# Fast path of the cross-attention kernel: softmax offset and bound, value-column layout, and the turning and normalising of outputs

A Trainium2 kernel in raw Bass, reviewed for correctness before it was run.

## The reference

~~~python
import numpy as np
import jax
import jax.numpy as jnp
def _softmax(x, axis=-1):
    return jax.nn.softmax(x, axis=axis)
def _gelu(x):
    return jax.nn.gelu(x, approximate=True)
def _silu(x):
    return jax.nn.silu(x)
def _sigmoid(x):
    return jax.nn.sigmoid(x)
def _layernorm(x, axis=-1, eps=1e-05):
    m = jnp.mean(x, axis=axis, keepdims=True)
    v = jnp.var(x, axis=axis, keepdims=True)
    return (x - m) / jnp.sqrt(v + eps)
def _scatter_add(tgt, idx, src, axis=0):
    return tgt.at[idx].add(src)
def _segment_sum(src, seg, n):
    return jax.ops.segment_sum(src, seg, n)
kernel_name = 'mk_xattn_seq_d1_seqx_r8_1af5b7'
def setup_inputs(seed: int=0):
    np.random.seed(seed)
    _w = jnp.asarray
    def _rec_inputs():
        import jax
        import jax.numpy as jnp
        _rk = jax.random.key(seed)
        x = -0.0002928 + 1 * jax.random.normal(jax.random.fold_in(_rk, 1), (16, 100, 128), jnp.float32)
        _lenS = 100 - jax.random.randint(jax.random.fold_in(_rk, 7), (16,), 0, max(1, 100 // 4) + 1, jnp.int32)
        _lenS2 = 1444 - jax.random.randint(jax.random.fold_in(_rk, 8), (16,), 0, max(1, 1444 // 4) + 1, jnp.int32)
        _ctx_1024P = jax.random.normal(jax.random.fold_in(_rk, 11), (16, 16, 128), jnp.float32)
        _ctx_1024c = jax.random.dirichlet(jax.random.fold_in(_rk, 511), 0.3 * jnp.ones((16,), jnp.float32), (16, 1444))
        _ctx_1024t = jnp.einsum('bsk,bkd->bsd', _ctx_1024c, _ctx_1024P)
        _ctx_1024t = _ctx_1024t * jax.lax.rsqrt(jnp.mean(jnp.square(_ctx_1024t)) + 1e-12) * 0.953939
        ctx_1024 = -1.39393e-06 + 0.999914 * (_ctx_1024t + 0.3 * jax.random.normal(jax.random.fold_in(_rk, 611), (16, 1444, 128), jnp.float32))
        return (x, ctx_1024)
    x, ctx_1024 = _rec_inputs()
    def _L0_xattn_setup():
        import jax, jax.numpy as jnp
        import numpy as np
        NUM_HEADS = 16
        NEG = jnp.float32(-2 ** 32 + 1)
        key = jax.random.key(seed)
        ks = jax.random.split(key, 6)
        B, S, D = (2, 256, 128)
        init = (2.0 / (D + D)) ** 0.5
        return {'queries': jax.random.normal(ks[0], (B, S, D), jnp.float32), 'keys': jax.random.normal(ks[1], (B, S, D), jnp.float32), 'values': jax.random.normal(ks[2], (B, S, D), jnp.float32), 'Wq': jax.random.normal(ks[3], (D, D), jnp.float32) * init, 'bq': jnp.zeros((D,), jnp.float32), 'Wk': jax.random.normal(ks[4], (D, D), jnp.float32) * init, 'bk': jnp.zeros((D,), jnp.float32), 'Wv': jax.random.normal(ks[5], (D, D), jnp.float32) * init, 'bv': jnp.zeros((D,), jnp.float32)}
    _L0_xattn_all = _L0_xattn_setup()
    _L0_xattn_in = {k: v for k, v in _L0_xattn_all.items() if k in ('Wq', 'bq', 'Wk', 'bk', 'Wv', 'bv')}
    del _L0_xattn_all
    return {'x': x, 'ctx_1024': ctx_1024, 'L0_xattn_Wq': _L0_xattn_in['Wq'], 'L0_xattn_bq': _L0_xattn_in['bq'], 'L0_xattn_Wk': _L0_xattn_in['Wk'], 'L0_xattn_bk': _L0_xattn_in['bk'], 'L0_xattn_Wv': _L0_xattn_in['Wv'], 'L0_xattn_bv': _L0_xattn_in['bv']}
def reference(x, ctx_1024, L0_xattn_Wq, L0_xattn_bq, L0_xattn_Wk, L0_xattn_bk, L0_xattn_Wv, L0_xattn_bv):
    import jax
    import jax.numpy as jnp
    def _L0_xattn_ref(queries, keys, values, Wq, bq, Wk, bk, Wv, bv):
        import jax, jax.numpy as jnp
        import numpy as np
        NUM_HEADS = 16
        NEG = jnp.float32(-2 ** 32 + 1)
        H = NUM_HEADS
        B, Sq, D = queries.shape
        Sk = keys.shape[1]
        dh = D // H
        Q = jax.nn.relu(queries @ Wq + bq)
        K = jax.nn.relu(keys @ Wk + bk)
        V = jax.nn.relu(values @ Wv + bv)
        Qh = Q.reshape(B, Sq, H, dh).transpose(2, 0, 1, 3)
        Kh = K.reshape(B, Sk, H, dh).transpose(2, 0, 1, 3)
        Vh = V.reshape(B, Sk, H, dh).transpose(2, 0, 1, 3)
        scale = jnp.float32(1.0 / dh ** 0.5)
        scores = jnp.einsum('hbqd,hbkd->hbqk', Qh, Kh) * scale
        key_mask = jnp.sign(jnp.abs(jnp.sum(jax.lax.stop_gradient(keys), axis=-1)))
        scores = jnp.where(key_mask[None, :, None, :] == 0.0, NEG, scores)
        attn = jax.nn.softmax(scores, axis=-1)
        q_mask = jnp.sign(jnp.abs(jnp.sum(jax.lax.stop_gradient(queries), axis=-1)))
        attn = attn * q_mask[None, :, :, None]
        out = jnp.einsum('hbqk,hbkd->hbqd', attn, Vh)
        out = out.transpose(1, 2, 0, 3).reshape(B, Sq, D)
        return out + queries
    x = _L0_xattn_ref(x, ctx_1024, ctx_1024, L0_xattn_Wq, L0_xattn_bq, L0_xattn_Wk, L0_xattn_bk, L0_xattn_Wv, L0_xattn_bv)
    return x
_drawn_inputs = setup_inputs
def setup_inputs(seed=0):
    import zlib
    import numpy as np
    out = dict(_drawn_inputs(seed))
    spreads = {'L0_xattn_bq': (0.0, 0.8), 'L0_xattn_bk': (0.0, 2.0), 'L0_xattn_bv': (0.0, 0.1)}
    factors = {}
    for name, (base, spread) in spreads.items():
        noise = np.random.default_rng([zlib.crc32(name.encode()), seed]).standard_normal(out[name].shape)
        drawn = base * np.exp(spread * noise) if base else spread * noise
        out[name] = jnp.asarray(drawn.astype(out[name].dtype))
    for name, factor in factors.items():
        out[name] = (out[name] * factor).astype(out[name].dtype)
    return out
~~~

## The kernel before

This version passed the check below.

Parts that the change does not touch are left out, as marked.

~~~python
from contextlib import ExitStack
import concourse.bass as bass
from concourse import mybir
F32 = mybir.dt.float32
F32R = mybir.dt.float32r
I32 = mybir.dt.int32
ALU = mybir.AluOpType
ACT = mybir.ActivationFunctionType
AX = mybir.AxisListType
P = 128
BANK = 512
SLOTS = 4
HEADS = 16
QUAD = 4
PAIR = 2
VCOLS = 32
SCORE_SLOTS = 3
PROB_SLOTS = 4
LEAD = 2
SHIFT = 40.0
BOUND_LIMIT = 100.0
DEN_FLOOR = 1e-30
WARM_UPS = 9
NEG = float(2 ** 32)
def attention(
    nc: bass.Bass,
    x: bass.AP,
    xT: bass.AP,
    ctxT: bass.AP,
    Wq: bass.AP,
# ... lines 31 to 36 left out
):
    B, SQ, D = x.shape
    SK = ctxT.shape[2]
    DH = D // HEADS
    SCALE = 1.0 / DH ** 0.5
    KT = -(-SK // P)
    SKP = KT * P
    QUADS = HEADS // QUAD
    PAIRS = HEADS // PAIR
    HALVES = 2
    HALF_PAIRS = PAIRS // HALVES
    HALF_QUADS = QUADS // HALVES
    UNITS = KT * HALVES
    QCOLS = QUAD * SQ
    PCOLS = PAIR * SQ
    HV = DH + 1
    USED_VCOLS = PAIR * DH + 1
    VW = D + 1
    VGROUP = 3
    VGROUPS = KT // VGROUP
    KCHUNKS = SKP // BANK
    QB = 4
    QGROUPS = B // QB
    assert PAIR == 2 and D == P and DH * QUAD == 32 and VGROUP * VW <= BANK and HALF_PAIRS * VCOLS == P
    assert LEAD * HALF_QUADS == VGROUPS and UNITS % SCORE_SLOTS == 0 and UNITS % PROB_SLOTS == 0 and B % 2 == 0 and B % QB == 0
    assert QB * SQ <= BANK and 2 * QB * SQ <= SK and QGROUPS <= QUADS and QCOLS <= BANK and HALVES * PCOLS <= BANK
    KPIECES = 2
    Q_BANKS = (0, 5, 6, 7)
    K_BANKS = (1, 2, 3)
    V_BANKS = (0, 1, 2, 3)
    Q_SPREAD_BANK = 4
    K_SPREAD_BANKS = (4, 5, 6, 7)
    REPLICAS = SLOTS * QUADS
    Q_HIGH_AT, Q_LOW_AT, K_HIGH_AT, K_LOW_AT, SELECTOR_SLOTS = 0, 2, 6, 7, 11
    ctx = ExitStack()
    with ctx:
        def sb(name, shape, dt=F32):
            return ctx.enter_context(nc.sbuf_tensor(name, shape, dt))
        def sem(name):
            return ctx.enter_context(nc.semaphore(name))
        wq_sb = sb("wq_sb", [P, D])
        wk_sb = sb("wk_sb", [P, D])
        wv_sb = sb("wv_sb", [P, VW])
        bq_sb = sb("bq_sb", [P, 1])
        bk_sb = sb("bk_sb", [P, 1])
        bv_sb = sb("bv_sb", [P, D])
        ident = sb("ident", [P, P])
        blockmask = sb("blockmask", [P, QUAD])
        selectors = sb("selectors", [P, QUADS, SELECTOR_SLOTS, 32], F32R)
        shift_sb = sb("shift_sb", [P, 1])
        unused = sb("unused", [P, 1])
        keyT = sb("keyT", [P, 2, SKP])
        queryT = sb("queryT", [P, B * SQ])
        query_rep = sb("query_rep", [P, QUADS, B * SQ], F32R)
        query_bd = sb("query_bd", [P, 2, QUADS, QCOLS], F32R)
        k_raw = sb("k_raw", [P, SKP])
        k_cent = sb("k_cent", [P, SKP])
        k_high = sb("k_high", [P, SK], F32R)
        k_low = sb("k_low", [P, SK], F32R)
        k_parts = sb("k_parts", [P, 2, QUADS, SKP], F32R)
        k_chunk_max = sb("k_chunk_max", [P, KCHUNKS])
        k_max = sb("k_max", [P, 2])
        v_biased = sb("v_biased", [P, 2, VGROUP, D])
        keep = sb("keep", [P, KT])
        values = sb("values", [P, 2, KT, PAIRS, VCOLS])
        probs = sb("probs", [P, PROB_SLOTS, HALF_QUADS, QCOLS])
        o_sb = sb("o_sb", [P, HALVES * PCOLS])
        inv_den = sb("inv_den", [SQ, HALVES * PAIR, HALF_PAIRS])
        o_norm = sb("o_norm", [SQ, D])
# ... lines 106 to 125 left out
        xT_sb = values[:, 1].rearrange("p a b c -> p (a b c)")[:, 0:B * SQ]
        q_high = k_parts[:, 1, 0:QGROUPS, 0:QB * SQ]
        q_low = k_parts[:, 1, 0:QGROUPS, QB * SQ:2 * QB * SQ]
        psum = ctx.enter_context(nc.psum_tensor("psum", [P, SCORE_SLOTS * HALF_QUADS + 2, BANK], F32))
        scores_ps = psum[:, 0:SCORE_SLOTS * HALF_QUADS, :].rearrange("p (a b) c -> p a b c", b=HALF_QUADS)
        o_ps = psum[:, SCORE_SLOTS * HALF_QUADS, :]
        work_ps = psum[:, SCORE_SLOTS * HALF_QUADS + 1, :]
        first_xT_loaded = sem("first_xT_loaded")
        xT_loaded = sem("xT_loaded")
        wq_loaded = sem("wq_loaded")
        bq_loaded = sem("bq_loaded")
        bk_loaded = sem("bk_loaded")
        wk_loaded = sem("wk_loaded")
        wv_loaded = sem("wv_loaded")
        x_loaded = sem("x_loaded")
        first_keys_loaded = [sem(f"first_keys_loaded{c}") for c in range(KCHUNKS)]
        key_loaded = [sem("even_keys_loaded"), sem("odd_keys_loaded")]
        pads_zeroed = sem("pads_zeroed")
        consts_ready = sem("consts_ready")
        ones_ready = sem("ones_ready")
        table_loaded = sem("table_loaded")
        values_zeroed = sem("values_zeroed")
        ident_ready = sem("ident_ready")
        mask_step = sem("mask_step")
        q_projected = sem("q_projected")
        q_relued = sem("q_relued")
        q_split = sem("q_split")
        selecting = sem("selecting")
# ... lines 154 to 203 left out
        WORKS = KCHUNKS + VGROUPS
        def works_before(b):
            return 0 if isinstance(b, int) and b == 0 else (WORKS + 1) * b - 1
        def pairs_loop(eng, first, last, body):
            with nc.Fori(0, (last - first) // 2, engines=[eng.engine], hint_back_edge=True) as i:
                for k in range(2):
                    body(first + k + 2 * i, (first + k) % 2)
        def general_path(eng, body, after=lambda: None):
            eng.wait_ge(path_chosen, 1)
            passed = eng.value_load(bounded[0:1, 0:1], min_val=0, max_val=B)
# ... lines 214 to 221 left out
        def _(sp):
# ... lines 223 to 248 left out
            for ready, count, source, slots in ((q_relued, 2 * QGROUPS, q_high, (0, 1)), (q_split, 3, q_low, (2, 3))):
                sp.wait_ge(ready, count)
                for t in range(QUADS):
                    for n in slots:
                        sp.dma_start(
                            query_rep[32 * n:32 * n + 32, t, :].rearrange("p (g n) -> p g n", n=QB * SQ).bitcast(F32),
                            source[32 * t:32 * t + 32].bitcast(F32)).then_inc(q_replicated, 16)
            def batch(b, parity, more=True, before=True):
                if more:
                    if before:
                        sp.wait_ge(work_free, works_before(b))
                    else:
                        sp.wait_ge(first_evacuated, KCHUNKS + VGROUPS)
                    load_keys(b + 2, parity)
                if before:
                    sp.wait_ge(scores_ready, UNITS * b)
                else:
                    sp.wait_ge(first_q_selected, 1)
# ... lines 267 to 275 left out
            store(B - 1)
            sp.wait_ge(out_stored, 16 * B)
            def general(b):
                sp.dma_start(keyT[:, 0, 0:SK], row(ctxT, b)).then_inc(g_loaded, 16)
                sp.wait_ge(g_out_made, b + 1)
                sp.dma_start(row(out, b), g_out[:]).then_inc(g_stored, 16)
            general_path(sp, general, lambda: sp.wait_ge(g_stored, 16 * B))
        @block.gpsimd
        def _(pool):
            nc.gpsimd.memset(shift_sb[:], SHIFT).then_inc(consts_ready, 1)
            selected = selectors[:].bitcast(F32)
            nc.gpsimd.memset(selected, 0.0).then_inc(selecting, 1)
            pool.wait_ge(selecting, 1)
            for ones_at in (selected[:, :, 0:2], selected[:, :, 4:7], selected[:, :, 8:9], selected[:, :, 10:11]):
                nc.gpsimd.memset(ones_at, 1.0).then_inc(selecting, 1)
            pool.wait_ge(selecting, 5)
            nc.gpsimd.affine_select(out=selectors[:], in_=selected, compare_op=ALU.is_equal, fill=0.0, base=0,
                                    pattern=[[-32, QUADS], [0, SELECTOR_SLOTS], [-1, 32]], channel_multiplier=1
                                    ).then_inc(selecting, 1)
            nc.gpsimd.memset(blockmask[:], 1.0).then_inc(mask_step, 1)
            pool.wait_ge(mask_step, 1)
            for s in range(SLOTS):
                part = blockmask[32 * s:32 * s + 32, :]
                nc.gpsimd.affine_select(out=part, in_=part, compare_op=ALU.is_ge, fill=0.0, base=0,
                                        pattern=[[-DH, QUAD]], channel_multiplier=1).then_inc(mask_step, 1)
            pool.wait_ge(mask_step, 1 + SLOTS)
            for s in range(SLOTS):
                part = blockmask[32 * s:32 * s + 32, :]
                nc.gpsimd.affine_select(out=part, in_=part, compare_op=ALU.is_ge, fill=0.0, base=DH - 1,
                                        pattern=[[DH, QUAD]], channel_multiplier=-1).then_inc(mask_step, 1)
            pool.wait_ge(mask_step, 1 + 2 * SLOTS)
            nc.gpsimd.memset(keyT[:, :, SK:SKP], 0.0).then_inc(pads_zeroed, 1)
            nc.gpsimd.memset(wv_sb[:, D:VW], 1.0).then_inc(pads_zeroed, 1)
            nc.gpsimd.memset(ident[:], 0.0).then_inc(ident_ready, 1)
            pool.wait_ge(ident_ready, 1)
            nc.gpsimd.affine_select(out=ident[:], in_=ident[:], compare_op=ALU.not_equal, fill=1.0, base=0,
                                    pattern=[[-1, P]], channel_multiplier=1).then_inc(ident_ready, 1)
            pool.wait_ge(ident_ready, 2)
            nc.gpsimd.memset(values[:, 0, :, :, USED_VCOLS:], 0.0).then_inc(values_zeroed, 1)
            nc.gpsimd.memset(k_parts[:, :, :, SK:SKP].bitcast(F32), 0.0).then_inc(pads_zeroed, 1)
            nc.gpsimd.memset(head_sum[:], 1.0).then_inc(selectors_ready, 1)
            pool.wait_ge(selectors_ready, 1)
            nc.gpsimd.affine_select(out=head_sum[:], in_=head_sum[:], compare_op=ALU.is_ge, fill=0.0, base=0,
                                    pattern=[[-DH, HEADS]], channel_multiplier=1).then_inc(selectors_ready, 1)
            pool.wait_ge(selectors_ready, 2)
            nc.gpsimd.affine_select(out=head_sum[:], in_=head_sum[:], compare_op=ALU.is_ge, fill=0.0,
                                    base=DH - 1, pattern=[[DH, HEADS]], channel_multiplier=-1
                                    ).then_inc(selectors_ready, 1)
            pool.wait_ge(q_projected, QGROUPS)
            nc.gpsimd.memset(values[:, 1, :, :, USED_VCOLS:], 0.0).then_inc(values_zeroed, 1)
        @block.scalar
        def _(act):
            act.dma_start(wq_sb[:], Wq).then_inc(wq_loaded, 16)
            act.dma_start(xT_sb[:, 0:QB * SQ].rearrange("p (b q) -> p b q", b=QB), xT[:, 0:QB, :]
                          ).then_inc(first_xT_loaded, 16)
            act.dma_start(bq_sb[:], bq).then_inc(bq_loaded, 16)
            act.dma_start(bk_sb[:], bk).then_inc(bk_loaded, 16)
            act.dma_start(xT_sb[:, QB * SQ:].rearrange("p (b q) -> p b q", q=SQ), xT[:, QB:, :]
                          ).then_inc(xT_loaded, 16)
            def relu_queries(g):
                act.wait_ge(q_projected, g + 1)
                for target in (queryT[:, g * QB * SQ:(g + 1) * QB * SQ], q_high[:, g, :]):
                    nc.scalar.activation(target, psum[:, Q_BANKS[g], 0:QB * SQ], ACT.Relu, bias=bq_sb[:]
                                         ).then_inc(q_relued, 1)
            act.wait_ge(consts_ready, 1)
            nc.scalar.activation(unused[:], shift_sb[:], ACT.Exp).then_inc(table_loaded, 1)
            act.wait_ge(bq_loaded, 16)
            relu_queries(0)
            act.wait_ge(first_q_selected, 1)
            act.wait_ge(mask_step, 1 + 2 * SLOTS)
            for h in range(QUAD):
                nc.scalar.activation(query_bd[:, 0, :, h * SQ:(h + 1) * SQ],
                                     psum[:, Q_SPREAD_BANK, 0:QUADS * SQ].rearrange("p (t q) -> p t q", q=SQ),
                                     ACT.Copy, scale=blockmask[:, h:h + 1]).then_inc(first_q_spread, 1)
            for g in range(1, QGROUPS):
                relu_queries(g)
            for c in range(KCHUNKS):
                end = min((c + 1) * BANK, SK)
                for t in range(QUADS):
                    act.wait_ge(first_k_selected, c * QUADS + t + 1)
                    nc.scalar.activation(k_parts[:, 0, t, c * BANK:end], psum[:, K_SPREAD_BANKS[t], 0:end - c * BANK],
                                         ACT.Copy).then_inc(first_k_spread, 1)
            def batch(b, parity):
                for u in range(UNITS):
                    act.wait_ge(scores_ready, UNITS * b + u + 1)
                    if not isinstance(b, int) or b > 0 or u >= PROB_SLOTS:
                        act.wait_ge(pv_done, UNITS * b + u + 1 - PROB_SLOTS)
                    nc.scalar.activation(probs[:, u % PROB_SLOTS], scores_ps[:, u % SCORE_SLOTS, :, 0:QCOLS],
                                         ACT.Exp, bias=shift_sb[:], scale=SCALE).then_inc(probs_ready, 1)
            batch(0, 0)
            pairs_loop(act, 1, B - 1, batch)
            batch(B - 1, 1)
            def general(b):
                with nc.Fori(0, HEADS, engines=[act.engine]) as h:
                    n = b * HEADS + h
                    act.wait_ge(g_masked, 4 * n + 4)
                    nc.scalar.activation(g_scores[:, 0:SK], g_scores[:, 0:SK], ACT.Exp, bias=g_stat[:, 1:2],
                                         accum_out=g_stat[:, 2:3]).then_inc(g_exped, 1)
            general_path(act, general)
        @block.tensor
        def _(pe):
            def work(index):
                if not isinstance(index, int) or index > 0:
                    pe.wait_ge(work_free, index)
            def project_keys(bank, parity, c, part, parts):
                end = min((c + 1) * BANK, SK)
                step = BANK // parts
                at, to = c * BANK + part * step, min(c * BANK + (part + 1) * step, end)
                return nc.tensor.matmul(bank[:, at - c * BANK:to - c * BANK], wk_sb[:], keyT[:, parity, at:to],
                                        start=True, stop=True)
            def project_values(bank, parity, g, n):
                kt = g * VGROUP + n
                return nc.tensor.matmul(bank[:, n * VW:(n + 1) * VW], keyT[:, parity, kt * P:(kt + 1) * P],
                                        wv_sb[:], start=True, stop=True)
            def turn_outputs():
                for n in range(HALVES * PAIR):
                    own = (n % PAIR) * DH
                    mm = nc.tensor.matmul(
                        work_ps[0:SQ, n * HALF_PAIRS * HV:(n + 1) * HALF_PAIRS * HV], o_sb[:, n * SQ:(n + 1) * SQ],
                        ident[:].rearrange("p (c w) -> p c w", w=VCOLS)[:, :, own:own + HV],
                        start=True, stop=True)
                return mm
            def prepare(b, parity, k, piece, index):
                if k == 0 and piece == 0:
                    pe.wait_ge(key_loaded[parity], 8 * (b - parity) + 16 * parity)
                if piece == 0:
                    work(index)
                if k < KCHUNKS:
                    mm = project_keys(work_ps, parity, k, piece, KPIECES)
                else:
                    mm = project_values(work_ps, parity, k - KCHUNKS, piece)
                if piece == (KPIECES if k < KCHUNKS else VGROUP) - 1:
                    mm.then_inc(work_filled, 1)
            def scores(b, parity, u):
                kt, half = divmod(u, HALVES)
                if isinstance(b, int) and b == 0:
                    if u == 0:
                        pe.wait_ge(first_k_spread, QUADS)
                        pe.wait_ge(first_q_spread, QUAD)
                    elif u == LEAD:
                        pe.wait_ge(first_k_spread, KCHUNKS * QUADS)
# ... lines 417 to 419 left out
                if not isinstance(b, int) or b > 0 or u >= SCORE_SLOTS:
                    pe.wait_ge(probs_ready, UNITS * b + u + 1 - SCORE_SLOTS)
                for n in range(HALF_QUADS):
                    t = half * HALF_QUADS + n
                    mm = nc.tensor.matmul(scores_ps[:, u % SCORE_SLOTS, n, 0:QCOLS],
                                          k_parts[:, parity, t, kt * P:(kt + 1) * P],
                                          query_bd[:, parity, t, :], start=True, stop=True)
                mm.then_inc(scores_ready, 1)
            def value_products(b, parity, u):
                kt, half = divmod(u, HALVES)
                if u == 0:
                    pe.wait_ge(v_ready, (KT + 1) * (b + 1))
                    if not isinstance(b, int) or b > 0:
                        pe.wait_ge(o_copied, b)
                pe.wait_ge(probs_ready, UNITS * b + u + 1)
                for c in range(HALF_PAIRS):
                    n, off = divmod(c * PCOLS, QCOLS)
                    mm = nc.tensor.matmul(
# ... lines 438 to 440 left out
                        start=(u == 0), stop=(kt == KT - 1), skip_group_check=True)
                mm.then_inc(pv_done, 1)
            OUTPUTS = (-1, 0)
            K, V = 0, KCHUNKS
            SIDE_WORK = (
# ... lines 446 to 452 left out
            GROUP = UNITS // len(SIDE_WORK)
            assert GROUP * len(SIDE_WORK) == UNITS and GROUP <= PROB_SLOTS and GROUP + 1 == len(SIDE_WORK[0])
            def batch(b, parity, first=False, last=False):
                used = works_before(b)
                def side_work(steps):
                    nonlocal used
                    for step in steps:
                        k, piece = step
                        if step == OUTPUTS:
                            if not first:
                                work(used)
                                pe.wait_ge(o_copied, b)
                                turn_outputs().then_inc(work_filled, 1)
                                used = used + 1
                        elif not last:
                            prepare(b + 1, 1 - parity, k, piece, used)
                            if piece == (KPIECES if k < KCHUNKS else VGROUP) - 1:
                                used = used + 1
                for group, places in enumerate(SIDE_WORK):
                    side_work(places[0])
                    for n in range(GROUP):
                        u = group * GROUP + n
                        if u + LEAD < UNITS:
                            scores(b, parity, u + LEAD)
                        elif not last:
                            scores(b + 1, 1 - parity, u + LEAD - UNITS)
                        side_work(places[1 + n])
                    if last and group == len(SIDE_WORK) // 2:
                        check_batches(used)
                    if last and group == len(SIDE_WORK) // 2 + 1:
# ... lines 483 to 486 left out
            def check_batches(used):
# ... lines 488 to 492 left out
                nc.tensor.matmul(work_ps[0:B, HEADS:HEADS + 1], kept_keys[:], ones[:, 0:1],
                                 start=True, stop=True).then_inc(checks_summed, 1)
            def count_batches():
                pe.wait_ge(check_step, 4)
                nc.tensor.matmul(work_ps[0:1, 0:1], batch_checks[:, 3:4], ones[0:B, 0:1],
                                 start=True, stop=True).then_inc(checks_summed, 1)
            def project_queries(g):
                nc.tensor.matmul(psum[:, Q_BANKS[g], 0:QB * SQ], wq_sb[:], xT_sb[:, g * QB * SQ:(g + 1) * QB * SQ],
                                 start=True, stop=True).then_inc(q_projected, 1)
            def first_scores(u):
                pe.wait_ge(first_evacuated, KCHUNKS + (u + 1) * HALF_QUADS)
                scores(0, 0, u)
            def select(bank, t, high, low, high_at, low_at):
                nc.tensor.matmul(bank, selectors[:, t, high_at:high_at + SLOTS, :], high, start=True, stop=False)
                return nc.tensor.matmul(bank, selectors[:, t, low_at:low_at + SLOTS, :], low, start=False, stop=True)
            pe.wait_ge(ones_ready, 1)
            for _ in range(WARM_UPS):
                nc.tensor.matmul(psum[:, Q_SPREAD_BANK, 0:P], ones[:], ones[:], start=True, stop=True)
# ... lines 511 to 519 left out
            for t in range(QUADS):
                mm = select(psum[:, Q_SPREAD_BANK, t * SQ:(t + 1) * SQ], t, q_high[:, 0, 0:SQ], q_low[:, 0, 0:SQ],
                            Q_HIGH_AT, Q_LOW_AT)
            mm.then_inc(first_q_selected, 1)
            pe.wait_ge(xT_loaded, 16)
            for g in range(1, QGROUPS):
# ... lines 526 to 529 left out
            for g in range(VGROUPS):
                if g > 0:
                    pe.wait_ge(first_evacuated, g)
                for n in range(VGROUP):
                    mm = project_values(psum[:, V_BANKS[g], :], 0, g, n)
                mm.then_inc(first_projected, 1)
            for c in range(KCHUNKS):
                end = min((c + 1) * BANK, SK)
# ... lines 538 to 541 left out
                for t in range(QUADS):
# ... lines 543 to 546 left out
                    else:
                        pe.wait_ge(first_q_spread, QUAD)
                    select(psum[:, K_SPREAD_BANKS[t], 0:end - c * BANK], t, k_high[:, c * BANK:end],
                           k_low[:, c * BANK:end], K_HIGH_AT, K_LOW_AT).then_inc(first_k_selected, 1)
                if c == KCHUNKS - 2:
                    first_scores(0)
            pe.wait_ge(pads_zeroed, 3)
            pe.wait_ge(ident_ready, 2)
            for u in range(1, LEAD):
                first_scores(u)
            batch(0, 0, first=True)
            pairs_loop(pe, 1, B - 1, batch)
            used = batch(B - 1, 1, last=True)
            pe.wait_ge(path_chosen, 1)
            pe.wait_ge(o_copied, B)
            turn_outputs().then_inc(work_filled, 1)
            def general(b):
                pe.wait_ge(g_loaded, 16 * (b + 1))
                for c in range(KCHUNKS):
                    nc.tensor.matmul(psum[:, c, :], wk_sb[:], keyT[:, 0, c * BANK:(c + 1) * BANK],
                                     start=True, stop=True)
                    nc.tensor.matmul(psum[:, KCHUNKS + c, :], ones[:], keyT[:, 0, c * BANK:(c + 1) * BANK],
                                     start=True, stop=True).then_inc(g_projected, 1)
                pe.wait_ge(g_keys_made, 3 * (b + 1))
                for kt in range(KT):
                    c, n = divmod(kt, BANK // P)
                    nc.tensor.matmul(psum[:, c, n * P:(n + 1) * P], keyT[:, 0, kt * P:(kt + 1) * P],
                                     wv_sb[:, 0:D], start=True, stop=True).then_inc(g_values_projected, 1)
                with nc.Fori(0, HEADS, engines=[pe.engine]) as h:
                    n = b * HEADS + h
                    pe.wait_ge(g_prepared, 2 * (b + 1))
                    pe.wait_ge(g_query_made, n + 1)
                    for c in range(KCHUNKS):
                        mm = nc.tensor.matmul(psum[0:SQ, c, :], g_query, g_keys[:, c * BANK:(c + 1) * BANK],
                                              start=True, stop=True)
                    mm.then_inc(g_scored, 1)
                    pe.wait_ge(g_exped, n + 1)
                    for kt in range(KT):
                        c, m = divmod(kt, BANK // P)
                        mm = nc.tensor.transpose(psum[:, KCHUNKS + c, m * P:m * P + SQ],
                                                 g_scores[:, kt * P:(kt + 1) * P], ident[0:SQ, 0:SQ])
                    mm.then_inc(g_transposed, 1)
                    pe.wait_ge(g_copied, n + 1)
                    for kt in range(KT):
                        mm = nc.tensor.matmul(work_ps[0:SQ, 0:DH], g_probsT[:, kt, 0:SQ],
                                              g_values[:, kt, bass.ds(h * DH, DH)],
                                              start=(kt == 0), stop=(kt == KT - 1))
                    mm.then_inc(g_summed, 1)
            general_path(pe, general)
        @block.vector
        def _(dve):
            v = nc.vector
            def read_keys(b, k0, before=True):
                for c in range(KCHUNKS):
                    end = min((c + 1) * BANK, SK)
# ... lines 602 to 607 left out
                    v.tensor_scalar(k_raw[:, c * BANK:end], bank[:, 0:end - c * BANK], bk_sb[:], None,
                                    ALU.add, ALU.max, accum_out=k_chunk_max[:, c:c + 1]).then_inc(free, 1)
            def max_keys(b, parity, k0, before=True):
                dve.wait_ge(work_free if before else first_evacuated, k0 + KCHUNKS)
                v.tensor_reduce(k_max[:, parity:parity + 1], k_chunk_max[:], AX.X, ALU.max).then_inc(k_max_ready, 1)
                dve.wait_ge(k_max_ready, 2 * b + 1)
                v.tensor_scalar(k_max[:, parity:parity + 1], k_max[:, parity:parity + 1], 0.0, None, ALU.max
# ... lines 615 to 626 left out
            def finish_values(b, parity, g, index, before=True):
                rows = slice(g * VGROUP, (g + 1) * VGROUP)
                filled, free, bank = (work_filled, work_free, work_ps) if before else \
                    (first_projected, first_evacuated, psum[:, V_BANKS[g], :])
                dve.wait_ge(filled, index + 1)
                work = bank[:, 0:VGROUP * VW].rearrange("p (n w) -> p n w", w=VW)
                v.tensor_scalar(keep[:, rows], work[:, :, D], 0.0, None, ALU.not_equal).then_inc(keep_ready, 1)
                v.tensor_tensor(v_biased[:, g % 2], work[:, :, 0:D],
                                bv_sb[:].unsqueeze(1).to_broadcast([P, VGROUP, D]), ALU.add
                                ).then_inc(free, 1)
                dve.wait_ge(keep_ready, VGROUPS * b + g + 1)
                dve.wait_ge(free, index + 1)
                for n in range(VGROUP):
                    kt = g * VGROUP + n
                    v.tensor_scalar(values[:, parity, kt, :, 0:PAIR * HV].rearrange(
                                        "p a (j w) -> p a j w", w=HV)[:, :, :, 0:DH],
                                    v_biased[:, g % 2, n].rearrange("p (a j w) -> p a j w", j=PAIR, w=DH),
                                    0.0, keep[:, kt:kt + 1], ALU.max, ALU.mult).then_inc(v_ready, 1)
            def finish_keep(b, parity):
                v.tensor_copy(values[:, parity, :, :, DH],
                              keep[:].unsqueeze(2).to_broadcast([P, KT, PAIRS])).then_inc(v_ready, 1)
                at = slice(b, b + 1) if isinstance(b, int) else bass.ds(b, 1)
                v.tensor_reduce(kept_keys[:, at], keep[:], AX.X, ALU.add).then_inc(kept_counted, 1)
            def spread_queries(b, parity):
                src = query_rep[:, :, b * SQ:(b + 1) * SQ] if isinstance(b, int) else \
                    query_rep[:, :, bass.ds(b * SQ, SQ)]
                for t in range(QUADS):
                    ins = v.tensor_tensor(
                        query_bd[:, parity, t, :].rearrange("p (h q) -> p h q", h=QUAD),
                        src[:, t].bitcast(F32).unsqueeze(1).to_broadcast([P, QUAD, SQ]),
                        blockmask[:].unsqueeze(2).to_broadcast([P, QUAD, SQ]), ALU.mult)
                ins.then_inc(qbd_ready, 1)
            def copy_outputs(b):
                dve.wait_ge(pv_done, UNITS * (b + 1))
                v.tensor_copy(o_sb[:], o_ps[:, 0:HALVES * PCOLS]).then_inc(o_copied, 1)
            def finish_outputs(b, index):
                dve.wait_ge(work_filled, index + 1)
                sums = work_ps[0:SQ, 0:HALVES * PAIR * HALF_PAIRS * HV]
                dens = sums.rearrange("q (r n) -> q r n", r=HALVES)[:, :, DH:2 * HALF_PAIRS * HV - DH].rearrange(
                    "q r (j n) -> q r j n", j=PAIR)[:, :, :, ::HV]
                v.tensor_scalar(inv_den[:].rearrange("q (r j) c -> q r j c", j=PAIR), dens, DEN_FLOOR, None, ALU.max
                                ).then_inc(den_read, 1)
                dve.wait_ge(den_read, b + 1)
                v.reciprocal(inv_den[:], inv_den[:]).then_inc(den_inverted, 1)
                dve.wait_ge(den_inverted, b + 1)
                o = o_norm[:].rearrange("q (r c j d) -> q r c j d", r=HALVES, c=HALF_PAIRS, j=PAIR)
                t = sums.rearrange("q (r j c w) -> q r j c w", r=HALVES, j=PAIR, w=HV)
                i = inv_den[:].rearrange("q (r j) c -> q r j c", j=PAIR)
                for j, done in ((0, o_half_normed), (1, work_free)):
                    v.tensor_tensor(o[:, :, :, j, :], t[:, :, j, :, j:j + DH],
                                    i[:, :, j, :].unsqueeze(3).to_broadcast([SQ, HALVES, HALF_PAIRS, DH]),
                                    ALU.mult).then_inc(done, 1)
                dve.wait_ge(o_half_normed, b + 1)
                dve.wait_ge(work_free, index + 1)
                at = slice(b, b + 1) if isinstance(b, int) else bass.ds(b, 1)
                v.scalar_tensor_tensor(out=out_sb[:, at, :].rearrange("q a d -> q (a d)"), in0=o_norm[:],
                                       scalar=q_mask[:, at], in1=x_sb[:, at, :].rearrange("q a d -> q (a d)"),
                                       op0=ALU.mult, op1=ALU.add).then_inc(out_ready, 1)
            def batch(b, parity, first=False, last=False):
# ... lines 686 to 700 left out
                if not last:
                    center_keys(k_cent, 1 - parity, k_cent_ready)
                    if first:
                        dve.wait_ge(values_zeroed, 2)
                    finish_values(b + 1, 1 - parity, 0, used)
                    dve.wait_ge(k_high_ready, b + 2)
# ... lines 707 to 724 left out
            def mask_queries():
                dve.wait_ge(x_loaded, 16)
                v.tensor_reduce(q_sum[:], x_sb[:], AX.X, ALU.add).then_inc(q_masked, 1)
                dve.wait_ge(q_masked, 2)
                v.tensor_scalar(q_mask[:], q_sum[:], 0.0, None, ALU.not_equal).then_inc(q_masked, 1)
                dve.wait_ge(q_masked, 3)
            def max_queries():
# ... lines 732 to 734 left out
            def low_queries(groups, at):
                relued = queryT[:].rearrange("p (g n) -> p g n", n=QB * SQ)
                v.tensor_tensor(q_low[:, groups, at], relued[:, groups, at], q_high[:, groups, at].bitcast(F32),
                                ALU.subtract).then_inc(q_split, 1)
            v.memset(ones[:], 1.0).then_inc(ones_ready, 1)
            dve.wait_ge(q_relued, 2)
            low_queries(slice(0, 1), slice(0, SQ))
# ... lines 742 to 753 left out
            dve.wait_ge(wv_loaded, 32)
            dve.wait_ge(values_zeroed, 1)
            for g in range(VGROUPS):
                finish_values(0, 0, g, KCHUNKS + g, False)
# ... lines 758 to 761 left out
            dve.wait_ge(checks_summed, 1)
            v.tensor_reduce(batch_checks[:, 0:1], work_ps[0:B, 0:HEADS], AX.X, ALU.max).then_inc(check_step, 1)
            v.tensor_scalar(batch_checks[:, 2:3], work_ps[0:B, HEADS:HEADS + 1], 0.5, None, ALU.is_ge
                            ).then_inc(check_step, 1)
# ... lines 766 to 771 left out
            dve.wait_ge(checks_summed, 2)
            v.tensor_copy(bounded[:], work_ps[0:1, 0:1]).then_inc(path_chosen, 1)
            copy_outputs(B - 1)
            finish_outputs(B - 1, used)
            def flat(ap, parts=P):
                return ap.rearrange("p (c n) -> p c n", n=BANK)
            def general(b):
# ... lines 779 to 793 left out
                dve.wait_ge(g_prepared, 2 * b + 1)
                v.tensor_scalar(g_values, g_values, 0.0, None, ALU.max).then_inc(g_prepared, 1)
                with nc.Fori(0, HEADS, engines=[dve.engine]) as h:
                    n = b * HEADS + h
# ... lines 798 to 806 left out
                    dve.wait_ge(g_masked, 4 * n + 2)
                    v.tensor_reduce(g_stat[:, 0:1], g_scores[:, 0:SK], AX.X, ALU.max).then_inc(g_masked, 1)
                    dve.wait_ge(g_masked, 4 * n + 3)
                    v.memset(g_scores[:, SK:SKP], 0.0)
                    v.tensor_scalar(g_stat[:, 1:2], g_stat[:, 0:1], -1.0, None, ALU.mult).then_inc(g_masked, 1)
                    dve.wait_ge(g_exped, n + 1)
                    v.reciprocal(g_stat[:, 3:4], g_stat[:, 2:3]).then_inc(g_inverted, 1)
# ... lines 814 to 829 left out
def kernel(**inputs):
# ... lines 831 to 846 left out
    args = [nc.dram_tensor(f"in_{name}", value.shape, mybir.dt.from_np(value.dtype), kind="ExternalInput").ap()
            for name, value in arrays.items()]
    args.append(nc.dram_tensor("out", a["x"].shape, F32, kind="ExternalOutput").ap())
# ... lines 850 to 853 left out
~~~

## The change

The fast path drops the constant offset inside the exponential and lowers the score bound that admits it to 60, so the probabilities of centred keys need no bias tensor. The value block of each head pair becomes 16 contiguous value columns followed by one keep column. The accumulated outputs are turned by four plain PE transposes that fill a whole PSUM bank, instead of matmuls against a slice of the identity. Normalisation then reads numerators and denominators out of that 32-wide layout.

~~~diff
--- before.py
+++ after.py
@@ -16,10 +16,9 @@
 VCOLS = 32
 SCORE_SLOTS = 3
 PROB_SLOTS = 4
 LEAD = 2
-SHIFT = 40.0
-BOUND_LIMIT = 100.0
+BOUND_LIMIT = 60.0
 DEN_FLOOR = 1e-30
 WARM_UPS = 9
 NEG = float(2 ** 32)
 def attention(
@@ -48,18 +47,17 @@
     HALF_QUADS = QUADS // HALVES
     UNITS = KT * HALVES
     QCOLS = QUAD * SQ
     PCOLS = PAIR * SQ
-    HV = DH + 1
-    USED_VCOLS = PAIR * DH + 1
     VW = D + 1
     VGROUP = 3
     VGROUPS = KT // VGROUP
     KCHUNKS = SKP // BANK
     QB = 4
     QGROUPS = B // QB
-    assert PAIR == 2 and D == P and DH * QUAD == 32 and VGROUP * VW <= BANK and HALF_PAIRS * VCOLS == P
-    assert LEAD * HALF_QUADS == VGROUPS and UNITS % SCORE_SLOTS == 0 and UNITS % PROB_SLOTS == 0 and B % 2 == 0 and B % QB == 0
+    assert D == P and DH * QUAD == 32 and VGROUP * VW <= BANK and HALF_PAIRS * VCOLS == P
+    assert UNITS % SCORE_SLOTS == 0 and UNITS % PROB_SLOTS == 0 and B % 2 == 0 and B % QB == 0
+    assert LEAD * HALF_QUADS == VGROUPS
     assert QB * SQ <= BANK and 2 * QB * SQ <= SK and QGROUPS <= QUADS and QCOLS <= BANK and HALVES * PCOLS <= BANK
     KPIECES = 2
     Q_BANKS = (0, 5, 6, 7)
     K_BANKS = (1, 2, 3)
@@ -82,9 +80,8 @@
         bv_sb = sb("bv_sb", [P, D])
         ident = sb("ident", [P, P])
         blockmask = sb("blockmask", [P, QUAD])
         selectors = sb("selectors", [P, QUADS, SELECTOR_SLOTS, 32], F32R)
-        shift_sb = sb("shift_sb", [P, 1])
         unused = sb("unused", [P, 1])
         keyT = sb("keyT", [P, 2, SKP])
         queryT = sb("queryT", [P, B * SQ])
         query_rep = sb("query_rep", [P, QUADS, B * SQ], F32R)
@@ -140,9 +137,8 @@
         x_loaded = sem("x_loaded")
         first_keys_loaded = [sem(f"first_keys_loaded{c}") for c in range(KCHUNKS)]
         key_loaded = [sem("even_keys_loaded"), sem("odd_keys_loaded")]
         pads_zeroed = sem("pads_zeroed")
-        consts_ready = sem("consts_ready")
         ones_ready = sem("ones_ready")
         table_loaded = sem("table_loaded")
         values_zeroed = sem("values_zeroed")
         ident_ready = sem("ident_ready")
@@ -281,9 +277,8 @@
                 sp.dma_start(row(out, b), g_out[:]).then_inc(g_stored, 16)
             general_path(sp, general, lambda: sp.wait_ge(g_stored, 16 * B))
         @block.gpsimd
         def _(pool):
-            nc.gpsimd.memset(shift_sb[:], SHIFT).then_inc(consts_ready, 1)
             selected = selectors[:].bitcast(F32)
             nc.gpsimd.memset(selected, 0.0).then_inc(selecting, 1)
             pool.wait_ge(selecting, 1)
             for ones_at in (selected[:, :, 0:2], selected[:, :, 4:7], selected[:, :, 8:9], selected[:, :, 10:11]):
@@ -310,9 +305,9 @@
             pool.wait_ge(ident_ready, 1)
             nc.gpsimd.affine_select(out=ident[:], in_=ident[:], compare_op=ALU.not_equal, fill=1.0, base=0,
                                     pattern=[[-1, P]], channel_multiplier=1).then_inc(ident_ready, 1)
             pool.wait_ge(ident_ready, 2)
-            nc.gpsimd.memset(values[:, 0, :, :, USED_VCOLS:], 0.0).then_inc(values_zeroed, 1)
+            nc.gpsimd.memset(values[:, 0, :, :, PAIR * DH + 1:], 0.0).then_inc(values_zeroed, 1)
             nc.gpsimd.memset(k_parts[:, :, :, SK:SKP].bitcast(F32), 0.0).then_inc(pads_zeroed, 1)
             nc.gpsimd.memset(head_sum[:], 1.0).then_inc(selectors_ready, 1)
             pool.wait_ge(selectors_ready, 1)
             nc.gpsimd.affine_select(out=head_sum[:], in_=head_sum[:], compare_op=ALU.is_ge, fill=0.0, base=0,
@@ -321,9 +316,9 @@
             nc.gpsimd.affine_select(out=head_sum[:], in_=head_sum[:], compare_op=ALU.is_ge, fill=0.0,
                                     base=DH - 1, pattern=[[DH, HEADS]], channel_multiplier=-1
                                     ).then_inc(selectors_ready, 1)
             pool.wait_ge(q_projected, QGROUPS)
-            nc.gpsimd.memset(values[:, 1, :, :, USED_VCOLS:], 0.0).then_inc(values_zeroed, 1)
+            nc.gpsimd.memset(values[:, 1, :, :, PAIR * DH + 1:], 0.0).then_inc(values_zeroed, 1)
         @block.scalar
         def _(act):
             act.dma_start(wq_sb[:], Wq).then_inc(wq_loaded, 16)
             act.dma_start(xT_sb[:, 0:QB * SQ].rearrange("p (b q) -> p b q", b=QB), xT[:, 0:QB, :]
@@ -336,10 +331,10 @@
                 act.wait_ge(q_projected, g + 1)
                 for target in (queryT[:, g * QB * SQ:(g + 1) * QB * SQ], q_high[:, g, :]):
                     nc.scalar.activation(target, psum[:, Q_BANKS[g], 0:QB * SQ], ACT.Relu, bias=bq_sb[:]
                                          ).then_inc(q_relued, 1)
-            act.wait_ge(consts_ready, 1)
-            nc.scalar.activation(unused[:], shift_sb[:], ACT.Exp).then_inc(table_loaded, 1)
+            act.wait_ge(ones_ready, 1)
+            nc.scalar.activation(unused[:], ones[:, 0:1], ACT.Exp).then_inc(table_loaded, 1)
             act.wait_ge(bq_loaded, 16)
             relu_queries(0)
             act.wait_ge(first_q_selected, 1)
             act.wait_ge(mask_step, 1 + 2 * SLOTS)
@@ -360,9 +355,9 @@
                     act.wait_ge(scores_ready, UNITS * b + u + 1)
                     if not isinstance(b, int) or b > 0 or u >= PROB_SLOTS:
                         act.wait_ge(pv_done, UNITS * b + u + 1 - PROB_SLOTS)
                     nc.scalar.activation(probs[:, u % PROB_SLOTS], scores_ps[:, u % SCORE_SLOTS, :, 0:QCOLS],
-                                         ACT.Exp, bias=shift_sb[:], scale=SCALE).then_inc(probs_ready, 1)
+                                         ACT.Exp, scale=SCALE).then_inc(probs_ready, 1)
             batch(0, 0)
             pairs_loop(act, 1, B - 1, batch)
             batch(B - 1, 1)
             def general(b):
@@ -386,15 +381,12 @@
             def project_values(bank, parity, g, n):
                 kt = g * VGROUP + n
                 return nc.tensor.matmul(bank[:, n * VW:(n + 1) * VW], keyT[:, parity, kt * P:(kt + 1) * P],
                                         wv_sb[:], start=True, stop=True)
-            def turn_outputs():
+            def transpose_outputs():
                 for n in range(HALVES * PAIR):
-                    own = (n % PAIR) * DH
-                    mm = nc.tensor.matmul(
-                        work_ps[0:SQ, n * HALF_PAIRS * HV:(n + 1) * HALF_PAIRS * HV], o_sb[:, n * SQ:(n + 1) * SQ],
-                        ident[:].rearrange("p (c w) -> p c w", w=VCOLS)[:, :, own:own + HV],
-                        start=True, stop=True)
+                    mm = nc.tensor.transpose(work_ps[0:SQ, n * P:(n + 1) * P], o_sb[:, n * SQ:(n + 1) * SQ],
+                                             ident[:])
                 return mm
             def prepare(b, parity, k, piece, index):
                 if k == 0 and piece == 0:
                     pe.wait_ge(key_loaded[parity], 8 * (b - parity) + 16 * parity)
@@ -461,9 +453,9 @@
                         if step == OUTPUTS:
                             if not first:
                                 work(used)
                                 pe.wait_ge(o_copied, b)
-                                turn_outputs().then_inc(work_filled, 1)
+                                transpose_outputs().then_inc(work_filled, 1)
                                 used = used + 1
                         elif not last:
                             prepare(b + 1, 1 - parity, k, piece, used)
                             if piece == (KPIECES if k < KCHUNKS else VGROUP) - 1:
@@ -558,9 +550,9 @@
             pairs_loop(pe, 1, B - 1, batch)
             used = batch(B - 1, 1, last=True)
             pe.wait_ge(path_chosen, 1)
             pe.wait_ge(o_copied, B)
-            turn_outputs().then_inc(work_filled, 1)
+            transpose_outputs().then_inc(work_filled, 1)
             def general(b):
                 pe.wait_ge(g_loaded, 16 * (b + 1))
                 for c in range(KCHUNKS):
                     nc.tensor.matmul(psum[:, c, :], wk_sb[:], keyT[:, 0, c * BANK:(c + 1) * BANK],
@@ -637,14 +629,13 @@
                 dve.wait_ge(keep_ready, VGROUPS * b + g + 1)
                 dve.wait_ge(free, index + 1)
                 for n in range(VGROUP):
                     kt = g * VGROUP + n
-                    v.tensor_scalar(values[:, parity, kt, :, 0:PAIR * HV].rearrange(
-                                        "p a (j w) -> p a j w", w=HV)[:, :, :, 0:DH],
-                                    v_biased[:, g % 2, n].rearrange("p (a j w) -> p a j w", j=PAIR, w=DH),
+                    v.tensor_scalar(values[:, parity, kt, :, 0:PAIR * DH],
+                                    v_biased[:, g % 2, n].rearrange("p (a w) -> p a w", w=PAIR * DH),
                                     0.0, keep[:, kt:kt + 1], ALU.max, ALU.mult).then_inc(v_ready, 1)
             def finish_keep(b, parity):
-                v.tensor_copy(values[:, parity, :, :, DH],
+                v.tensor_copy(values[:, parity, :, :, PAIR * DH],
                               keep[:].unsqueeze(2).to_broadcast([P, KT, PAIRS])).then_inc(v_ready, 1)
                 at = slice(b, b + 1) if isinstance(b, int) else bass.ds(b, 1)
                 v.tensor_reduce(kept_keys[:, at], keep[:], AX.X, ALU.add).then_inc(kept_counted, 1)
             def spread_queries(b, parity):
@@ -660,21 +651,18 @@
                 dve.wait_ge(pv_done, UNITS * (b + 1))
                 v.tensor_copy(o_sb[:], o_ps[:, 0:HALVES * PCOLS]).then_inc(o_copied, 1)
             def finish_outputs(b, index):
                 dve.wait_ge(work_filled, index + 1)
-                sums = work_ps[0:SQ, 0:HALVES * PAIR * HALF_PAIRS * HV]
-                dens = sums.rearrange("q (r n) -> q r n", r=HALVES)[:, :, DH:2 * HALF_PAIRS * HV - DH].rearrange(
-                    "q r (j n) -> q r j n", j=PAIR)[:, :, :, ::HV]
-                v.tensor_scalar(inv_den[:].rearrange("q (r j) c -> q r j c", j=PAIR), dens, DEN_FLOOR, None, ALU.max
-                                ).then_inc(den_read, 1)
+                t = work_ps[0:SQ, :].rearrange("q (rj c w) -> q rj c w", c=HALF_PAIRS, w=VCOLS)
+                v.tensor_scalar(inv_den[:], t[:, :, :, PAIR * DH], DEN_FLOOR, None, ALU.max).then_inc(den_read, 1)
                 dve.wait_ge(den_read, b + 1)
                 v.reciprocal(inv_den[:], inv_den[:]).then_inc(den_inverted, 1)
                 dve.wait_ge(den_inverted, b + 1)
                 o = o_norm[:].rearrange("q (r c j d) -> q r c j d", r=HALVES, c=HALF_PAIRS, j=PAIR)
-                t = sums.rearrange("q (r j c w) -> q r j c w", r=HALVES, j=PAIR, w=HV)
+                t = work_ps[0:SQ, :].rearrange("q (r j c w) -> q r j c w", r=HALVES, j=PAIR, w=VCOLS)
                 i = inv_den[:].rearrange("q (r j) c -> q r j c", j=PAIR)
                 for j, done in ((0, o_half_normed), (1, work_free)):
-                    v.tensor_tensor(o[:, :, :, j, :], t[:, :, j, :, j:j + DH],
+                    v.tensor_tensor(o[:, :, :, j, :], t[:, :, j, :, j * DH:(j + 1) * DH],
                                     i[:, :, j, :].unsqueeze(3).to_broadcast([SQ, HALVES, HALF_PAIRS, DH]),
                                     ALU.mult).then_inc(done, 1)
                 dve.wait_ge(o_half_normed, b + 1)
                 dve.wait_ge(work_free, index + 1)
~~~

## The check

The check is the build for the chip, then a run in the instruction-level simulator with its race detector on. The run must end, and the outputs must be finite and agree with the reference within bounds. The ways it can end:

A. it passes
B. a data race: two accesses to the same memory (SBUF, PSUM or DRAM) that nothing orders, a PSUM bank conflict among them
C. a semaphore race: a wait that different increments can meet, or an increment or clear that is not ordered with a wait and can change what the wait sees
D. deadlock or hang: instructions wait on each other for ever, whether the build finds the cycle, the simulator stops, or the run times out
E. NaN or inf turns up in an output or on the way
F. wrong values: finite, but they differ from the reference by more than the check allows
G. a read of memory that was never written or still holds another tile's data, or an access out of bounds
H. the build refuses the kernel: no space, an operand or instruction that the hardware rules do not allow, or a check of the builder such as low-precision accumulation
I. the chip stops the program with an error

## The review, before the run

Sizes used below: SQ=100, KT=12, UNITS=24, DH=8, VCOLS=32, HALVES=PAIR=2, HALF_PAIRS=4.

**Value layout.** `values[:, parity, kt, :, 0:PAIR * DH]` is [128, 8, 16]. The source `v_biased[...]` rearranged with `w=PAIR * DH` is also [128, 8, 16]. `finish_keep` writes column 16, and both memsets start at `PAIR * DH + 1` = 17. Columns 0–15, 16 and 17–31 therefore cover all 32 columns, with no gap and no overlap. The old layout also zeroed from 17, so no stale column appears. This matters because `values[:, 1]` once held `xT_sb`. `v_ready` still gets 12+1 increments per batch, against the wait `(KT + 1) * (b + 1)`.

**Turning outputs.** `o_sb` holds partitions (c, w) and columns (half, j, q). Transpose n takes [128, 100] and writes `work_ps[0:SQ, n * P:(n + 1) * P]`. The four together end at column 512, exactly one bank. Operands and output are F32, and `ident[:]` is [128,128], matching the 128 input partitions. The general path already builds the same call form. PE waits `ident_ready` 2 before batch 0.

If each transpose clears the bank's written bits, the earlier data remains. The Trainium skill's PSUM page says such a clear touches bits, not data, and nothing here accumulates. The zero columns 17–31 keep the input finite.

**Normalising.** `(rj c w)` splits 512 into 4·4·32. `t[:, :, :, PAIR * DH]` is [100,4,4], equal to `inv_den`. The second view, r j c w, gives c=4. `t[:, :, j, :, j * DH:(j + 1) * DH]` is [100,2,4,8], matching `o[:, :, :, j, :]` and the broadcast reciprocal. Head order (r, c, j) agrees with the pair order of `values` and the column order of `o_ps`. Each tensor operation has one PSUM input.

**Ordering on work_ps.** The wider write is still guarded by `work(used)` and `pe.wait_ge(o_copied, b)`. The last transpose increments `work_filled`. DVE's final read increments `work_free`, and its earlier reads precede that in the same stream. The count is one per batch, as before. After the last batch, `path_chosen` separates the check sums in this bank from the transposes. Earlier key and value work used these columns under the same pair of semaphores.

**Warm-up activation.** It now reads `ones[:, 0:1]` after `act.wait_ge(ones_ready, 1)`. DVE's memset is the first instruction of its stream and supplies that increment, so there is no cycle. PE only reads `ones` alongside it. `consts_ready` and `shift_sb` have no remaining use in the visible code.

The removed wait also happened to order ScalarE behind GpSimd before the first Exp with the default bias. If the builder's zero bias were written by GpSimd without its own barrier, that first Exp would race with it. The batch Exps come after `mask_step` in any case. The old warm-up already used the default bias, so the form builds.

**Numerics.** Keys are centred on their maximum and queries are relued, so scores are at most 0. With the bound, the exponent lies in [-60, 0]. e^-60 is about 8.8e-27, a normal fp32 number and well above `DEN_FLOOR` 1e-30. The sum is at most 1444. Without the offset nothing overflows, and the ratio is unchanged.

**Does the data meet 60?** The exact check lines are not shown. Per-batch query maxima are near 2.5 plus a bias of spread 0.8. Key maxima are near 3.7 plus a bias of spread 2. Eight products times 0.354 give roughly 26 with a spread of about 7. The worst of 256 head–batch pairs should be in the mid to high forties. A failure would select the general path, which does not use the shift or the new layout and should still be correct, only slower.

**Build.** SBUF shrinks and one semaphore goes. Every visible use of `HV`, `USED_VCOLS`, `SHIFT` and `turn_outputs` is replaced. An unseen use is the only build risk.

**Least trusted place:** the `BOUND_LIMIT` gate, since it can switch the executed path. Next is the default bias of the warm-up Exp.

A 0.89, B 0.03, C 0.01, D 0.01, E 0.01, F 0.02, G 0.01, H 0.02, I 0.00

Forecast: A

## The result

The version passed the check.

## Why

The change passes because its three parts were each changed at every printed place that depends on them, while the printed semaphore protocol around the output bank stayed the same.

**Value columns.** The writer of the values uses `values[:, parity, kt, :, 0:PAIR * DH]`, columns 0 to 15. `finish_keep` writes column `PAIR * DH`, which is 16. Both memsets start at `PAIR * DH + 1`, which is 17, and the old `USED_VCOLS` was also 17. All 32 columns of each pair block are therefore covered.

A memset starting one column later would have left column 17 unwritten for parity 0. For parity 1 it would have left query data there in the first 50 of the 96 blocks, since `xT_sb` is a view of the first 1600 columns of `values[:, 1]`, and no printed line writes that column in the other blocks. The value products read all 32 columns of each block, and DVE's copy into `o_sb` reads all 128 rows of `o_ps`, so those columns must stay finite even though no result uses them.

**Output layout.** Four transposes of [128, 100] land at `n * P:(n + 1) * P` and end at column 512, exactly one bank of fp32. The denominators come from `t[:, :, :, PAIR * DH]`, shape [100, 4, 4], which matches `inv_den`. The numerators come from `j * DH:(j + 1) * DH` in the order r, j, c, w.

Keeping the old `j:j + DH` would have shifted the second head of each pair: columns 1 to 8 in place of 8 to 15. Leaving the keep column at `DH` would have put the mask over the second head's first value. The first slip gives finite wrong numbers if the fast path supplies the output. The second would also leave column 16, from which the denominators come, without a writer, so for parity 0 never-written memory would be read.

**The shared bank.** `work_ps` is bank 7. PE waits `work(used)` and `pe.wait_ge(o_copied, b)` before the transposes, and the last one increments `work_filled`. DVE starts with `dve.wait_ge(work_filled, index + 1)`, and its last read of the bank increments `work_free`. The write grew from 144 columns to 512, but these waits do not depend on the width.

After the last batch, `pe.wait_ge(path_chosen, 1)` keeps the transposes behind DVE's copy of the batch count out of the same bank.

**The removed offset.** Assuming the left-out lines centre keys at or below zero and compare scaled scores with the limit, the old exponent lay between 40 − 100 = −60 and 40. The new one lies between −60 and 0. The lower edge is the same, e^−60 is about 8.8e−27, and that is above `DEN_FLOOR = 1e-30`. A constant offset cancels between numerator and denominator.

Dropping `SHIFT` while keeping the limit of 100 would have admitted exponents near −100. Denominators below the floor would then be clamped and the outputs shrunk; this was not run.

**The warm-up.** `act.wait_ge(ones_ready, 1)` is met by DVE's memset of `ones`, which has no wait printed before it. That orders the read of `ones[:, 0:1]` and leaves no cycle. The race detector reported nothing for the first Exp without the `consts_ready` wait.

**Not settled.** The pass does not show which path supplied the final output. If the inputs exceeded 60, the general path would have written it, and the new layout's numbers would not have been compared with the reference. The lines that compute the bound are left out.

## On a chip

The Trainium skill's page "ScalarE: Activation LUTs" measures exp on trn2 at up to 165 ULP of error for inputs in [1, 2), which is outside the range used here; nothing shown says whether the simulator reproduces that error or how much margin the check left. The ordering of PE writes and DVE reads on bank 7 rests on semaphores in the code, but no chip run is shown.

## The review in hindsight

The forecast was right. The step that decided it was following each renamed column from writer to reader. Columns 0 to 15, 16 and 17 to 31 were shown to tile the 32-wide block. The two views of `work_ps` were then checked against `inv_den` and `o_norm` by shape and by head order.

The second deciding step was noticing that the wider bank write changes no handshake: `work(used)`, `o_copied`, `work_filled` and `work_free` count as before.

The numeric argument reached the right range, [-60, 0]. A shorter route was available in the diff itself: 40 − 100 = −60, so under the same reading of the bound the new limit keeps the old lower edge. That comparison shows that the new limit admits no lower exponent than the version before; the review's check of e^-60 against the floor was right as well.

The estimate of the data's largest bound, "the mid to high forties", is loose and neither confirmed nor refuted by the pass. The review handled this properly by noting that a miss selects the general path, which would still be correct, and by naming that gate as the least trusted place.

The worry about the warm-up's default bias was stated as conditional, and the run with the race detector closed it.

## What to carry to other kernels

When a packed layout changes, list the columns every writer covers and every reader takes, including padding that a later matrix operation reads without using. When a constant offset leaves an exponential, compute the exponent range before and after from the offset and the limit together, and compare the lower edge with any floor on the denominator. When a PSUM write widens inside one bank, check that the waits guard the whole bank rather than the columns formerly used. Where a data-dependent gate can choose another path, a pass alone does not show which path was compared.
